# A change to a kernel

A Trainium2 kernel in raw Bass. Each change is traced through the code before it is run; then its result is given, and at the end why.

## The inputs

The reference program's inputs, by name, type and shape:

~~~text
L0_attn_a_x: float32 [2, 1024, 128]
L0_attn_a_W_qk: float32 [128, 2048]
L0_attn_a_W_out: float32 [1024, 128]
L0_attn_b_W_in: float32 [128, 512]
L0_attn_b_b_in: float32 [512]
L0_attn_b_conv_w: float32 [256, 3]
L0_attn_b_conv_b: float32 [256]
L0_attn_b_W_dt: float32 [256, 64]
L0_attn_b_b_dt: float32 [64]
L0_attn_b_W_B: float32 [256, 64]
L0_attn_b_b_B: float32 [64]
L0_attn_b_W_C: float32 [256, 64]
L0_attn_b_b_C: float32 [64]
L0_attn_b_W_si: float32 [64, 256]
L0_attn_b_b_si: float32 [256]
L0_attn_b_D: float32 [256]
L0_attn_b_W_out: float32 [256, 128]
L0_attn_b_b_out: float32 [128]
L0_ffn_gate_w: float32 [128, 16]
L0_ffn_gate_b: float32 [16]
L0_ffn_shared_wg: float32 [128, 64]
L0_ffn_shared_wu: float32 [128, 64]
L0_ffn_shared_wd: float32 [64, 128]
L0_ffn_experts_wg: float32 [16, 128, 64]
L0_ffn_experts_wu: float32 [16, 128, 64]
L0_ffn_experts_wd: float32 [16, 64, 128]
~~~

## The kernel

This version passes the check below. Parts that the changes do not touch are left out, as marked.

~~~python
from contextlib import ExitStack
import concourse.bass as bass
from concourse import mybir
FP32 = mybir.dt.float32
F32R = mybir.dt.float32r
BF16 = mybir.dt.bfloat16
I32 = mybir.dt.int32
ALU = mybir.AluOpType
ACT = mybir.ActivationFunctionType
AX = mybir.AxisListType
P = 128
BATCH, SEQ, D = 2, 1024, 128
TOKENS = BATCH * SEQ
TILES = TOKENS // P
BANK = 512
GROUPS = TOKENS // BANK
PER = BANK // P
# ... lines 18 to 25 left out
INNER, STATE, TAPS = 256, 64, 3
# ... lines 27 to 31 left out
class Scope:
# ... lines 33 to 39 left out
    def sb(self, name, shape, dt=FP32):
        return self.stack.enter_context(self.nc.sbuf_tensor(f"{self.tag}_{name}", shape, dt))
    def ps(self, name, n=1):
        banks = [self.stack.enter_context(self.nc.psum_tensor(f"{self.tag}_{name}{i}", [P, BANK], FP32))
                 for i in range(n)]
        return banks if n > 1 else banks[0]
    def sem(self, name):
        return self.stack.enter_context(self.nc.semaphore(f"{self.tag}_{name}"))
# ... lines 48 to 56 left out
def scale_rows(dve, out, x, moments, rstd, done):
    for t in range(x.shape[1]):
        last = dve.tensor_scalar(out[:, t, :], x[:, t, :], moments[:, t, 0:1], rstd[:, t:t + 1], ALU.subtract, ALU.mult)
    last.then_inc(done, 1)
def layernorm_transposed(nc, s, k, load, banks, xn, sync_first, vector_first, gpsimd_work):
# ... lines 62 to 75 left out
    def norm(eng, n):
        eng.wait_ge(inverted, n + 1)
        scale_rows(eng, grp(xn, n), grp(k.x, n), grp(moments, n), cols(rstd, n), normed)
# ... lines 79 to 83 left out
    def high_part(act, n):
        act.wait_ge(transposed, n + 1)
        act.activation(k.xhi[:, n * BANK:(n + 1) * BANK], tp[n % EARLY][:, :], ACT.Copy).then_inc(high, 1)
    def low_part(dve, n):
        dve.wait_ge(high, n + 1)
        c = slice(n * BANK, (n + 1) * BANK)
        dve.tensor_tensor(k.xlo[:, c], tp[n % EARLY][:, :], k.xhi[:, c].bitcast(FP32), ALU.subtract).then_inc(low, 1)
    with nc.Block() as block:
        @block.sync
        def _(sp):
# ... lines 94 to 96 left out
        def _(pool):
            gpsimd_work(pool)
        @block.vector
        def _(dve):
            count = [0]
            def statistics(n):
# ... lines 103 to 107 left out
            for n in range(EARLY):
                statistics(n)
            for n in range(EARLY):
                invert(n)
                norm(dve, n)
            for n in range(EARLY, GROUPS):
                statistics(n)
# ... lines 115 to 120 left out
        def _(act):
# ... lines 122 to 128 left out
        def _(pe):
# ... lines 130 to 136 left out
    return later(norm), later(turn), later(high_part), later(low_part), low
# ... lines 138 to 150 left out
BURST_OF = [max(r for r, b in enumerate(BURSTS) if any(s == slot for s, _ in b)) for slot in range(NSLOT)]
# ... lines 152 to 168 left out
def attention(nc, k, w_qk, load_x, load_w_out):
    uses = ring_uses()
    number = {use: i for i, use in enumerate(uses)}
    with Scope(nc, "at") as s:
# ... lines 173 to 175 left out
        probs = s.sb("probs", [P, 2, NSLOT * BANK])
        sums = k.x[:, :, :].rearrange("p t d -> p (t d)").rearrange("p (l q) -> p l q", l=2)
# ... lines 178 to 180 left out
        w_hi = [s.sb(f"w_hi{i}", [P, 2, P], F32R) for i in range(2)]
        w_lo = [s.sb(f"w_lo{i}", [P, 2, P], F32R) for i in range(2)]
        inv = [s.sb(f"inv{h}", [P, BANK]) for h in range(2)]
# ... lines 184 to 189 left out
        after_query = s.sb("after_query", [P, BANK])
        ring = [s.stack.enter_context(nc.psum_tensor(f"at_ring{i}", [P, 2, BANK], FP32)) for i in range(3)]
# ... lines 192 to 221 left out
        def at_slot(slot, seg=0):
            return slot * BANK + P * sum(b - a for _, a, b in SLOTS[slot][:seg])
# ... lines 224 to 232 left out
        def split_w(pool, p):
            pool.wait_ge(w_loaded, 16 * (p + 1))
            wait(pool, proj_ready, 4 * (p - 1))
            pool.tensor_copy(w_hi[p % 2][:, :, :], w_raw[:, :, :]).then_inc(w_split, 1)
            pool.wait_ge(w_split, 2 * p + 1)
            pool.tensor_tensor(w_lo[p % 2][:, :, :], w_raw[:, :, :], w_hi[p % 2][:, :, :].bitcast(FP32),
                               ALU.subtract).then_inc(w_split, 1)
        def set_up(pool):
# ... lines 241 to 246 left out
            pool.affine_select(out=after_query[:, BANK - P:BANK], in_=after_query[:, BANK - P:BANK], compare_op=ALU.is_ge,
# ... lines 248 to 265 left out
        with nc.Block() as block:
            @block.sync
            def _(sp):
# ... lines 269 to 274 left out
            def _(pool):
                def add_up(unit, n):
# ... lines 277 to 282 left out
                    def add(a, b, left, right):
                        return pool.tensor_tensor(sums[:, :, a * P:b * P], left, right, ALU.add)
                    def more(a, b, slot, seg):
                        return add(a, b, sums[:, :, a * P:b * P], part(slot, seg, a, b))
                    if n == 0:
                        done = add(1, 4, part(0, 0, 1, 4), part(1, 0, 1, 4))
                    elif n == 1:
                        done = pool.tensor_copy(sums[:, :, 0:P], part(0, 0, 0, 1))
# ... lines 291 to 294 left out
                    elif n == 4:
                        done = add(4, 8, part(3, 0, 4, 8), part(4, 0, 4, 8))
# ... lines 297 to 317 left out
            def _(act):
                def keys_high(unit):
# ... lines 320 to 323 left out
                    bank = pair("K", unit)[:, :, :].rearrange("p h c -> p (h c)")
                    act.activation(k_t, bank, ACT.Copy).then_inc(kt_done, 1)
                    act.activation(kh[unit % 2][:, :], bank, ACT.Copy).then_inc(hi_done, 1)
                def queries_high(unit):
                    act.wait_ge(proj_ready, 2 * unit + 2)
                    bank = pair("Q", unit)[:, :, :].rearrange("p h c -> p (h c)")
                    act.activation(qh[unit % 2][:, :], bank, ACT.Copy).then_inc(hi_done, 1)
# ... lines 331 to 343 left out
                def exponentials(unit, slot):
# ... lines 345 to 348 left out
                    act.activation(probs[:, :, slot * BANK:(slot + 1) * BANK], pair("S", unit, slot)[:, :, :], ACT.Exp,
# ... lines 350 to 374 left out
            def _(dve):
                def queries_low(unit):
                    dve.wait_ge(hi_done, 2 * unit + 2)
                    bank = pair("Q", unit)[:, :, :].rearrange("p h c -> p (h c)")
                    dve.tensor_tensor(ql[unit % 2][:, :], bank, qh[unit % 2][:, :].bitcast(FP32), ALU.subtract)\
                       .then_inc(q_low, 1)
                def maxima(unit, m):
                    dve.wait_ge(max_ready, 2 * (NMAX * unit + m) + 2)
                    for i, a, b, at in MAX_FILLS[m]:
# ... lines 384 to 387 left out
                        for l in range(2):
                            sums_ps = pair("M", unit, m)[:, l, at:at + w]
                            last = dve.tensor_tensor_reduce(
                                out=sums_ps, in0=sums_ps, in1=after_query[:, BANK - w:BANK],
                                scale=1.0, scalar=MASKED, op0=ALU.add, op1=ALU.max,
# ... lines 393 to 398 left out
                def max_rows(unit):
                    dve.wait_ge(rows_ps_ready, 2 * unit + 2)
                    dve.tensor_tensor(m_rows[unit % 2][:, :].rearrange("r (i q) -> r i q", i=QT),
                                      misc[:, 0:P].unsqueeze(1).to_broadcast([P, QT, P]), bcast(neg_pick[:, :], P), ALU.mult)\
                       .then_inc(rows_done, 1)
                def scale_out(g, half):
                    dve.wait_ge(inv_done, 2 * g + half + 1)
                    dve.wait_ge(av_done, 2 * (NBURST * g + (NBURST if half else 1)))
                    at = (g // BATCH) * TOKENS + (g % BATCH) * SEQ + half * BANK
                    dve.tensor_tensor(k.attn_t[:, at:at + BANK], out_ps[:, :], inv[half][:, :], ALU.mult)\
# ... lines 409 to 442 left out
            def _(pe):
                def project(unit, what):
# ... lines 445 to 447 left out
                    for half in range(2):
                        at = (unit % BATCH) * SEQ + half * BANK
                        c, out = slice(at, at + BANK), pair(what, unit)[:, half, :]
                        pe.matmul(out, w_hi[p % 2][:, a, :], k.xhi[:, c], start=True, stop=False)
                        pe.matmul(out, w_hi[p % 2][:, a, :], k.xlo[:, c], start=False, stop=False)
                        last = pe.matmul(out, w_lo[p % 2][:, a, :], k.xhi[:, c], start=False, stop=True)
# ... lines 454 to 478 left out
                def scores(unit, slot):
# ... lines 480 to 485 left out
                    for seg, (j, a, b) in enumerate(SLOTS[slot]):
                        q, keys, o = slice(a * P, b * P), slice(j * P, (j + 1) * P), at_slot(slot, seg) - slot * BANK
                        to = [out[:, l, o:o + (b - a) * P] for l in range(2)]
                        for l in range(2):
                            pe.matmul(to[l], kh[u][rows(l), keys], qh[u][rows(l), q], start=True, stop=False)
                        for l in range(2):
                            pe.matmul(to[l], kh[u][rows(l), keys], ql[u][rows(l), q], start=False, stop=False)
                        for l in range(2):
                            pe.matmul(to[l], kl[u][rows(l), keys], qh[u][rows(l), q], start=False, stop=False)
                        for h in range(2 if a == j else 0):
                            for l in range(2):
                                pe.matmul(to[l][:, 0:P], mask2[rows(l), h, :], eye2[rows(l), h, :], start=False, stop=False)
                        for l in range(2):
                            last = pe.matmul(to[l], ones_r[rows(l), :], m_rows[u][rows(l), q], start=False, stop=True)
                            if seg + 1 == len(SLOTS[slot]):
                                last.then_inc(scores_ready, 1)
                def outputs(g, r):
# ... lines 503 to 507 left out
                    pe.wait_ge(exp_done, NSLOT * g + max(slot for slot, _ in BURSTS[r]) + 1)
# ... lines 509 to 518 left out
                def denominators(g, half):
# ... lines 520 to 523 left out
                    for l in range(2):
                        pe.matmul(misc[rows(l), :], ones[:, :], sums[:, l, half * BANK:(half + 1) * BANK],
# ... lines 526 to 566 left out
PREPARE = dict(statistics=-21, root=-17, norm=-16, residual=-15, turn=-14, high=-13,
               low=-13, logits=-10, sigmoid=-9, natural=-8, route1=-8, route2=-7, route3=-6, turn_w=-5, w_high=-5)
FINISH = dict(add_up=0, statistics=2, root=4, norm=4, turn=6, high=7, low=7)
SOURCE_TILES = [[-23, -22.8, -22.6, -22.4], [-20, -19, -18, -13.5], [-13.4, -9, -7.9, -7.8], [-4.9, -4.8, -4.7, -4.6]]
SOURCE_ADDED = [-22, -12.5, -5.5, -1.3]
SECOND = dict(norm=-5.8, turn=-4.5)
ORDER = ["source", "add_up", "sigmoid"] + [p for p in PREPARE if p != "sigmoid"]
def agenda(pieces, with_finish, tiles=False):
    found = []
    for n in range(GROUPS):
        for piece in pieces:
            if piece == "source":
                found += [(at, piece, n, t) for t, at in enumerate(SOURCE_TILES[n])] if tiles else \
                    [(SOURCE_ADDED[n], piece, n, 0)]
            if piece in PREPARE:
                at = PREPARE[piece] + STEPS * n
                if piece == "root" and n == 1:
# ... lines 584 to 590 left out
class GroupNorm:
    def __init__(self, s, tag):
        self.xn = s.sb(f"{tag}_xn", [P, PER, D])
        self.stats, self.moments = s.sb(f"{tag}_stats", [P, PER, 6]), s.sb(f"{tag}_moments", [P, PER, 2])
        self.sd, self.rstd = [s.sb(f"{tag}_{n}", [P, PER]) for n in ("sd", "rstd")]
        self.small, self.varied, self.rooted, self.normed, self.turned, self.high, self.low = [
            s.sem(f"{tag}_{n}") for n in ("small", "varied", "rooted", "normed", "turned", "high", "low")]
    def statistics(self, dve, n, x):
        row_statistics(dve, self.stats, self.moments, x, self.small, 2 * n, self.varied)
    def norm(self, dve, n, x):
        dve.wait_ge(self.rooted, n + 1)
        dve.reciprocal(self.rstd[:, :], self.sd[:, :]).then_inc(self.small, 1)
        dve.wait_ge(self.small, 2 * n + 2)
        wait(dve, self.turned, n)
        scale_rows(dve, self.xn, x, self.moments, self.rstd, self.normed)
    def low_part(self, dve, n, lo, hi, bank):
        dve.wait_ge(self.high, n + 1)
        dve.tensor_tensor(lo, bank[:, :], hi.bitcast(FP32), ALU.subtract).then_inc(self.low, 1)
    def root(self, act, n, eps):
        act.wait_ge(self.varied, n + 1)
        act.activation(self.sd[:, :], self.moments[:, :, 1], ACT.Sqrt, bias=eps[:, :]).then_inc(self.rooted, 1)
    def high_part(self, act, n, hi, bank):
        act.wait_ge(self.turned, n + 1)
        act.activation(hi, bank[:, :], ACT.Copy).then_inc(self.high, 1)
    def turn(self, pe, n, bank, ident):
        pe.wait_ge(self.normed, n + 1)
        for t in range(PER):
            last = pe.transpose(bank[:, t * P:(t + 1) * P], self.xn[:, t, :], ident[:, :])
        last.then_inc(self.turned, 1)
def mixture(nc, tag, k, f, source, source_ready=None, load_x=None, weights=None, next_norm=False, store=None, ahead_of=None, first=None):
    with Scope(nc, tag) as s:
        g_ps, u_ps, acc, misc = s.ps("g", RING), s.ps("u", RING), s.ps("acc"), s.ps("misc", 2)
        src_ps = [g_ps[0], g_ps[1], u_ps[0], u_ps[1]]
        gate = [s.sb(f"gate{r}", [P, BANK]) for r in range(BUFS)]
        prod = [s.sb(f"prod{r}", [P, BANK]) for r in range(BUFS)]
        hid = [s.sb(f"hid{r}", [P, BANK]) for r in range(BUFS)]
        wb = [s.sb(f"wb{r}", [P, BANK]) for r in range(SPREAD)]
        wb_loaded = [s.sem(f"wb_loaded{r}") for r in range(SPREAD)]
        g_ready, u_ready = s.sem("g_ready"), s.sem("u_ready")
        gated, weighted = s.sem("gated"), s.sem("weighted")
        hid_ready, down_done, acc_used, stored = s.sem("hid_ready"), s.sem("down_done"), s.sem("acc_used"), s.sem("stored")
        x_loaded = [s.sem(f"x_loaded{n}") for n in range(GROUPS if load_x else 0)]
        sourced, added, summed = s.sem("sourced"), s.sem("added"), s.sem("summed")
        before, after = first or GroupNorm(s, "before"), GroupNorm(s, "after") if next_norm else None
        early = 1 if first else 0
        score_t = s.sb("score_t", [EXPERTS, BANK])
        full = [P, PER, EXPERTS]
        sc, w = s.sb("sc", full), s.sb("w", full)
        top, at_top = s.sb("top", [P, PER, 8]), s.sb("at_top", [P, PER, 8], mybir.dt.uint32)
        at_f, share = s.sb("at_f", [P, 2, PER]), s.sb("share", [P, 2, PER])
        picked, parts = s.sb("picked", [P, 2, PER, EXPERTS]), s.sb("parts", [P, 2, PER, EXPERTS])
        den, rec = s.sb("den", [P, PER]), s.sb("rec", [P, PER])
        logit_ready, scored, nat_ready, nat_read = [s.sem(n) for n in ("logit_ready", "scored", "nat_ready", "nat_read")]
        route_step, w_ready, wt_ready, wt_done, wt_stored = [
            s.sem(n) for n in ("route_step", "w_ready", "wt_ready", "wt_done", "wt_stored")]
        wt_far = nc.dram_tensor(f"{tag}_wt_far", [2, EXPERTS, BANK], FP32)
        if weights:
            raw = {n: s.sb(f"raw_{n}", [P, EXPERTS + 2, INTER]) for n in ("wg", "wu")}
            gate_raw = s.sb("gate_raw", [P, EXPERTS])
            iota_i = s.sb("iota_i", full, I32)
            loaded, split, padded, low_split, iota_made = [
                s.sem(n) for n in ("loaded", "split", "padded", "low_split", "iota_made")]
        def grp(t, n):
            return t[:, n * PER:(n + 1) * PER, :]
        def cols(n):
# ... lines 656 to 662 stand in the diff
                while todo and todo[0][0] <= g:
                    emit(*todo.pop(0)[1:])
                if g == -1:
                    step(None)
            step(NSTEPS)
            for item in todo:
                emit(*item[1:])
        with nc.Block() as block:
            @block.tensor
            def _(pe):
                def up(out, hi, lo, st, n):
                    wh = hi[:, 2 * st:2 * st + 2, :].rearrange("p e i -> p (e i)")
                    wl = lo[:, 2 * st:2 * st + 2, :].rearrange("p e i -> p (e i)")
                    pe.matmul(out[:, :], wh, k.xhi[:, cols(n)], start=True, stop=False)
                    pe.matmul(out[:, :], wh, k.xlo[:, cols(n)], start=False, stop=False)
                    return pe.matmul(out[:, :], wl, k.xhi[:, cols(n)], start=False, stop=True)
                def down(g):
                    n, st = divmod(g, STEPS)
                    pe.wait_ge(hid_ready, g + 1)
                    if st == 0:
                        wait(pe, acc_used, n)
                    for t in range(PER):
                        last = pe.matmul(acc[:, t * P:(t + 1) * P], hid[g % BUFS][:, t * P:(t + 1) * P],
                                         f.wd[:, st, :], start=(st == 0 and t == 0), stop=(st == LAST),
                                         skip_group_check=True)
                    last.then_inc(down_done, 1)
                def step(g):
                    if g is None:
                        pe.wait_ge(added, 3 - early)
                        if weights:
                            pe.wait_ge(low_split, 3)
# ... lines 694 to 701 left out
                    if g == 1:
                        pe.wait_ge(added, GROUPS - early)
# ... lines 704 to 707 left out
                    if g == 0:
                        emit("logits", 1, "first")
                    if g > 1:
                        down(g - 2)
                def emit(piece, n, kind):
                    if piece == "source":
                        if source_ready and n == 0 and kind == 0:
                            source_ready(pe)
                        last = source(pe, n * PER + kind, src_ps[n][:, kind * P:(kind + 1) * P])
# ... lines 717 to 728 left out
                    elif piece == "logits" and (n != 1 or kind == "first"):
# ... lines 730 to 734 left out
                        pe.matmul(o, f.gate_hi[:, :], k.xhi[:, cols(n)], start=True, stop=False)
                        pe.matmul(o, f.gate_hi[:, :], k.xlo[:, cols(n)], start=False, stop=False)
                        pe.matmul(o, f.gate_lo[:, :], k.xhi[:, cols(n)], start=False, stop=True)\
# ... lines 738 to 751 left out
                interleave(("source", "turn", "logits", "natural", "turn_w"), emit, step, tiles=True)
            @block.scalar
            def _(act):
                def step(g):
                    if g is None or g == NSTEPS:
# ... lines 757 to 760 left out
                def emit(piece, n, kind):
                    norm = before if kind == "prepare" else after
                    if piece == "root":
                        norm.root(act, n, k.eps)
                        if ahead_of and n == 1 and norm is after:
                            ahead_of.split_high(act)
                        if n == 0 and norm is before:
                            act.preload_act_table_set("sigmoid_and_others")
                    elif piece == "high":
                        norm.high_part(act, n, k.xhi[:, cols(n)], misc[0])
                        if weights and n == 0 and norm is before:
# ... lines 772 to 776 left out
                        if n == 1 and norm is before:
# ... lines 778 to 787 left out
                interleave(("root", "high", "sigmoid", "w_high"), emit, step)
            @block.vector
            def _(dve):
# ... lines 791 to 795 left out
                def step(g):
                    if g is None or g == NSTEPS:
# ... lines 798 to 807 left out
                    dve.tensor_tensor(hid[r][:, :], left[:, :], u_ps[g % RING][:, :], ALU.mult).then_inc(hid_ready, 1)
                def emit(piece, n, kind):
                    norm = before if kind == "prepare" else after
                    if piece == "source":
                        dve.wait_ge(sourced, n + 1 - early)
                        if load_x:
                            dve.wait_ge(x_loaded[n], 16)
                        dve.tensor_tensor(grp(k.x, n), grp(k.x, n),
                                          src_ps[n][:, :].rearrange("p (t d) -> p t d", t=PER), ALU.add)\
                           .then_inc(added, 1)
                    elif piece == "statistics":
                        if norm is before:
                            dve.wait_ge(added, n + 1 - early)
                        else:
                            dve.wait_ge(acc_used, n + 1)
                        norm.statistics(dve, n, grp(k.x, n))
                    elif piece == "norm":
                        if norm is before:
                            wait(dve, summed, n)
                        norm.norm(dve, n, grp(k.x, n))
                        if ahead_of and n == 1 and norm is after:
                            ahead_of.split_low(dve)
                    elif piece == "low":
                        norm.low_part(dve, n, k.xlo[:, cols(n)], k.xhi[:, cols(n)], misc[0])
                        if weights and n == 0 and norm is before:
# ... lines 833 to 835 left out
                    elif piece == "route1":
# ... lines 837 to 846 left out
                        dve.tensor_tensor(den[:, :], top[:, :, 0], top[:, :, 1], ALU.add)
# ... lines 848 to 850 left out
                    elif piece == "route2":
                        dve.tensor_copy(at_f[:, :, :], at_top[:, :, 0:2].rearrange("p t r -> p r t"))
                        then(dve.reciprocal(rec[:, :], den[:, :]))
                        dve.tensor_tensor(share[:, :, :], top[:, :, 0:2].rearrange("p t r -> p r t"),
                                          rec[:, :].unsqueeze(1).to_broadcast([P, 2, PER]), ALU.mult)
                        then(dve.tensor_tensor(picked[:, :, :, :], f.iota[:, :, :].unsqueeze(1).to_broadcast([P, 2, PER, EXPERTS]),
                                               at_f[:, :, :].unsqueeze(3).to_broadcast([P, 2, PER, EXPERTS]), ALU.is_equal))
                    elif piece == "route3":
                        then(dve.tensor_tensor(parts[:, :, :, :], picked[:, :, :, :],
                                               share[:, :, :].unsqueeze(3).to_broadcast([P, 2, PER, EXPERTS]), ALU.mult))
                        wait(dve, wt_ready, n)
                        dve.tensor_tensor(w[:, :, :], parts[:, 0, :, :], parts[:, 1, :, :], ALU.add).then_inc(w_ready, 1)
# ... lines 863 to 867 left out
                    elif piece == "add_up":
                        dve.wait_ge(down_done, STEPS * (n + 1))
                        dve.wait_ge(summed, n + 1)
                        dve.tensor_tensor(grp(k.x, n), grp(k.xr, n),
                                          acc[:, :].rearrange("p (t d) -> p t d", t=PER), ALU.add).then_inc(acc_used, 1)
                interleave(("source", "statistics", "norm", "low", "route1", "route2", "route3", "add_up"),
                           emit, step)
            @block.gpsimd
            def _(pool):
# ... lines 877 to 884 left out
                def step(g):
                    if g is None or g == NSTEPS:
                        return
                    n, st = divmod(g, STEPS)
                    if st < LAST:
# ... lines 890 to 893 left out
                        pool.tensor_tensor(prod[g % BUFS][:, :], gate[g % BUFS][:, :], wb[q % SPREAD][:, :], ALU.mult)\
                            .then_inc(weighted, 1)
                def emit(piece, n, kind):
# ... lines 897 to 900 left out
                    pool.tensor_tensor(grp(k.xr, n), grp(k.x, n), before.xn[:, :, :], ALU.add).then_inc(summed, 1)
                interleave(("residual",), emit, step)
            if True:
                @block.sync
                def _(sp):
# ... lines 906 to 927 left out
                    for n in range(GROUPS + 1):
# ... lines 929 to 934 left out
                        if n and store is not None:
# ... lines 936 to 939 left out
                    if store is not None:
                        sp.wait_ge(stored, 16 * GROUPS)
class StateSpaceWeights:
    def __init__(self, s, ins):
        KT = INNER // P
        self.ins, self.loaded, self.w_in_loaded = ins, s.sem("ssm_loaded"), s.sem("ssm_w_in_loaded")
        self.scaled, self.split = s.sem("ssm_scaled"), s.sem("ssm_split")
        self.w_main, self.tap_row = s.sb("w_main", [P, INNER]), s.sb("tap_row", [P, INNER, TAPS])
        self.b_row, self.edge = s.sb("b_row", [2, INNER]), s.sb("edge", [2, INNER])
        wide = [P, TAPS + 1, INNER]
        self.w_raw, self.w_hi, self.w_lo = s.sb("w_raw", wide), s.sb("w_hi", wide, F32R), s.sb("w_lo", wide, F32R)
        self.b_in = s.sb("b_in", [P, 2 * KT])
        self.conv_w, self.conv_b, self.skip = s.sb("conv_w", [P, KT, TAPS]), s.sb("conv_b", [P, KT]), s.sb("skip", [P, KT])
# ... lines 953 to 958 left out
    def load(self, sp):
# ... lines 960 to 967 left out
        sp.dma_start(self.w_raw[:, TAPS, :], ins["W_in"][:, INNER:2 * INNER]).then_inc(self.w_in_loaded, 16)
        sp.dma_start(self.tap_row[:, :, :].rearrange("p c t -> p (c t)"),
                     ins["conv_w"].rearrange("c t -> (c t)").partition_broadcast(P)).then_inc(self.w_in_loaded, 16)
        dma(self.b_row[:, :], ins["b_in"][0:INNER].partition_broadcast(2))
        dma(self.b_in[:, :], col(ins["b_in"]))
        dma(self.conv_w[:, :, :], ins["conv_w"].rearrange("(c p) t -> p c t", p=P))
        dma(self.conv_b[:, :], col(ins["conv_b"]))
        dma(self.skip[:, :], col(ins["D"]))
        for n in ("dt", "B", "C"):
            dma(self.w_s[n][:, :, :], ins[f"W_{n}"].rearrange("(c p) n -> p c n", p=P))
            for b in range(BATCH):
                dma(self.b_s[n][b * STATE:(b + 1) * STATE, :], ins[f"b_{n}"].rearrange("(p a) -> p a", a=1))
        for b in range(BATCH):
            dma(self.w_si[b * STATE:(b + 1) * STATE, :], ins["W_si"])
        dma(self.b_si[:, :], col(ins["b_si"]))
        dma(self.w_out[:, :, :], ins["W_out"].rearrange("(c p) n -> p c n", p=P))
        dma(self.b_out[:, :], ins["b_out"].partition_broadcast(P))
        sp.wait_ge(self.loaded, self.count)
    def scale_taps(self, pool):
        pool.wait_ge(self.w_in_loaded, 16 * 3)
        for t in range(TAPS):
            pool.tensor_tensor(self.w_raw[:, t, :], self.w_main[:, :], self.tap_row[:, :, t], ALU.mult)\
                .then_inc(self.scaled, 1)
    def split_high(self, act):
        act.wait_ge(self.scaled, TAPS)
        act.activation(self.w_hi[:, :, :], self.w_raw[:, :, :], ACT.Copy).then_inc(self.split, 1)
    def split_low(self, dve):
        dve.wait_ge(self.split, 1)
        dve.tensor_tensor(self.w_lo[:, :, :], self.w_raw[:, :, :], self.w_hi[:, :, :].bitcast(FP32), ALU.subtract)
SETS = BATCH * (INNER // P)
SSM_USES = [("main", i) for i in range(SETS)] + [("gate", 0), ("gate", 1)] + \
# ... lines 999 to 1004 stand in the diff
    with Scope(nc, "ss") as s:
        ring, st_ps, turn_ps = s.ps("ring", SSM_BANKS), s.ps("st", 3), s.ps("turn")
        w_s, b_s, w_si, b_si, b_out = v.w_s, v.b_s, v.w_si, v.b_si, v.b_out
        used = [0]
        def room(n):
            used[0] += n
            return k.attn_t[:, used[0] - n:used[0]]
        sg = [room(TOKENS) for _ in range(KT)]
        xs = [room(TOKENS) for _ in range(KT)]
        sig = [room(BANK) for _ in range(2)]
        dt_t, decay, drive, state, y = [s.sb(n, [P, SEQ]) for n in ("dt_t", "decay", "drive", "state", "y")]
        rows = PER * BATCH
        y_c = s.sb("y_c", [P, 2, rows, STATE])
        yt = s.sb("yt", [P, SEQ])
        stats, moments = s.sb("stats", [P, 2, rows, 6]), s.sb("moments", [P, 2, rows, 2])
        sd, rstd = [s.sb(n, [P, 2, rows]) for n in ("sd", "rstd")]
        late = GroupNorm(s, "late")
        main_ready, main_sig, xs_done = s.sem("main_ready"), s.sem("main_sig"), s.sem("xs_done")
        gate_ready, gate_done = s.sem("gate_ready"), s.sem("gate_done")
        link, edged, summed_up = s.sem("link"), s.sem("edged"), s.sem("summed_up")
        ssm_ready, dt_done, skipped = s.sem("ssm_ready"), s.sem("dt_done"), s.sem("skipped")
        y_done, nat_ready = s.sem("y_done"), s.sem("nat_ready")
        varied, rooted, normed, yt_ready, yt_done = [
            s.sem(n) for n in ("varied", "rooted", "normed", "yt_ready", "yt_done")]
        out_ready, closed = s.sem("out_ready"), s.sem("closed")
        first_z, sourced, biased, added = s.sem("first_z"), s.sem("sourced"), s.sem("biased"), s.sem("added")
        number = {use: i for i, use in enumerate(SSM_USES)}
        def bank(what, i):
            if (what, i) not in number:
                return st_ps[1 + i - SETS]
            return ring[number[(what, i)] % SSM_BANKS]
        def bank_free(pe, what, i):
            if (what, i) not in number:
                pe.wait_ge(y_done, 2)
                return
            at = number[(what, i)] - SSM_BANKS
            if at >= 0:
                before, j = SSM_USES[at]
                pe.wait_ge({"main": xs_done, "gate": gate_done, "out": closed}[before], j + 1)
        def tile(i):
            h, j = divmod(i, SETS)
            return h, j // KT, j % KT
        def out_tile(i):
            h, j = divmod(i, SETS)
            return h, j % BATCH, j // BATCH
        def tokens(b, h):
            return slice(b * SEQ + h * BANK, b * SEQ + (h + 1) * BANK)
        def half(h):
            return slice(h * BANK, (h + 1) * BANK)
        first_x = k.x[:, 0:PER, :]
        last_x = k.x[:, LATE * PER:(LATE + 1) * PER, :]
        last_cols = slice(LATE * BANK, (LATE + 1) * BANK)
        with nc.Block() as block:
            @block.gpsimd
            def _(pool):
                pool.wait_ge(v.loaded, v.count)
                pool.wait_ge(late.normed, 1)
                each = b_out[:, :].unsqueeze(1).to_broadcast([P, TILES, D])
                pool.tensor_tensor(k.x[:, :, :], k.x[:, :, :], each, ALU.add).then_inc(biased, 1)
                for i in range(2 * SETS):
                    h, b, c = tile(i)
# ... lines 1066 to 1074 stand in the diff
            def _(pe):
                def main(i):
                    h, b, c = tile(i)
                    bank_free(pe, "main", i)
                    out = bank("main", i)
                    if b * 2 + h == LATE:
                        pe.wait_ge(late.low, 1)
                    for t in reversed(range(TAPS)):
                        back = TAPS - 1 - t
                        skip = 2 if h == 0 and back else 0
                        at = b * SEQ + h * BANK
                        o, r = out[:, skip:BANK], slice(at + skip - back, at + BANK - back)
                        hi, lo = [w[:, t, c * P:(c + 1) * P] for w in (v.w_hi, v.w_lo)]
                        pe.matmul(o, hi, k.xhi[:, r], start=(back == 0), stop=False, skip_group_check=True)
                        pe.matmul(o, hi, k.xlo[:, r], start=False, stop=False, skip_group_check=True)
                        last = pe.matmul(o, lo, k.xhi[:, r], start=False, stop=(t == 0), skip_group_check=True)
                    if i == 0:
                        pe.wait_ge(edged, 2)
                    if h == 0:
                        for part in (k.xhi, k.xlo):
                            pe.matmul(out[:, 1:2], v.w_raw[:, 1, c * P:(c + 1) * P], part[:, b * SEQ:b * SEQ + 1].bitcast(FP32),
                                      start=False, stop=False, skip_group_check=True)
                        last = pe.matmul(out[:, 0:2], v.edge[:, c * P:(c + 1) * P], k.ident[0:2, 0:2], start=False, stop=True,
                                         skip_group_check=True)
                    last.then_inc(main_ready, 1)
                def gate(i):
                    h, b, c = tile(i)
                    bank_free(pe, "gate", i)
                    out, r = bank("gate", i)[:, :], tokens(b, h)
                    hi, lo = [w[:, TAPS, c * P:(c + 1) * P] for w in (v.w_hi, v.w_lo)]
                    pe.matmul(out, hi, k.xhi[:, r], start=True, stop=False)
                    pe.matmul(out, hi, k.xlo[:, r], start=False, stop=False)
                    pe.matmul(out, lo, k.xhi[:, r], start=False, stop=True).then_inc(gate_ready, 1)
                def states(h):
                    if h:
                        pe.wait_ge(y_done, h)
                    for q, name in enumerate(("dt", "B", "C")):
                        for b in range(BATCH):
                            if q == 0:
                                pe.wait_ge(xs_done, SETS * h + KT * (b + 1))
                            for c in range(KT):
                                last = pe.matmul(st_ps[q][b * STATE:(b + 1) * STATE, :], w_s[name][:, c, :],
                                                 xs[c][:, tokens(b, h)], start=(c == 0), stop=(c == KT - 1))
                        last.then_inc(ssm_ready, 1)
                def turn_y(h):
                    pe.wait_ge(y_done, h + 1)
                    if h:
                        pe.wait_ge(yt_done, h)
                    else:
                        pe.wait_ge(late.low, 1)
                    for t in range(PER):
                        at = (h * PER + t) * P
                        last = pe.transpose(turn_ps[:, t * P:(t + 1) * P], y[:, at:at + P], k.ident[:, :])
                    last.then_inc(nat_ready, 1)
                def turn_back(h):
                    pe.wait_ge(normed, h + 1)
                    for t in range(PER):
                        last = pe.transpose(turn_ps[:, t * P:(t + 1) * P],
                                            y_c[:, h, 2 * t:2 * t + 2, :].rearrange("p b s -> p (b s)"), k.ident[:, :])
                    last.then_inc(yt_ready, 1)
                def outputs(half_of):
                    pe.wait_ge(yt_done, half_of + 1)
                    for i in range(SETS * half_of, SETS * (half_of + 1)):
                        h, b, c = out_tile(i)
                        bank_free(pe, "out", i)
# ... lines 1140 to 1145 stand in the diff
                    for t in range(PER):
                        last = source(pe, t, st_ps[0][:, t * P:(t + 1) * P])
                    last.then_inc(sourced, 1)
                main(0)
                main(1)
                late.turn(pe, 0, turn_ps, k.ident)
                main(2)
                main(3)
                gate(0)
                gate(1)
                states(0)
                main(4)
                turn_y(0)
                main(5)
                main(6)
                turn_back(0)
                main(7)
                outputs(0)
                states(1)
                first_source()
                turn_y(1)
                for i in range(2, 2 * SETS - 1):
                    gate(i)
# ... lines 1169 to 1174 stand in the diff
                    _, _, c = tile(i)
                    act.wait_ge(main_ready, i + 1)
                    if i == 0:
                        act.wait_ge(summed_up, 4)
                    wait(act, xs_done, i - 1)
                    act.activation(sig[i % 2], bank("main", i)[:, :], ACT.Sigmoid, bias=v.bias[:, c:c + 1])\
                       .then_inc(main_sig, 1)
                def use_gate(i):
                    h, b, c = tile(i)
                    act.wait_ge(gate_ready, i + 1)
                    act.activation(sg[c][:, tokens(b, h)], bank("gate", i)[:, :], ACT.Sigmoid,
                                   bias=v.b_in[:, KT + c:KT + c + 1]).then_inc(gate_done, 1)
                def steps(h):
                    act.wait_ge(ssm_ready, 3 * h + 1)
                    act.activation(dt_t[:, half(h)], st_ps[0][:, :], ACT.Sigmoid, bias=b_s["dt"][:, :])\
                       .then_inc(dt_done, 1)
                def root(h):
                    act.preload_act_table_set("sqrt_and_others")
                    act.wait_ge(varied, h + 1)
                    act.activation(sd[:, h, :], moments[:, h, :, 1], ACT.Sqrt, bias=k.eps[:, :]).then_inc(rooted, 1)
                    act.preload_act_table_set("sigmoid_and_others")
                def copy(h):
                    act.wait_ge(yt_ready, h + 1)
                    act.activation(yt[:, half(h)], turn_ps[:, :], ACT.Copy).then_inc(yt_done, 1)
                act.preload_act_table_set("sqrt_and_others")
                late.root(act, 0, k.eps)
                act.preload_act_table_set("sigmoid_and_others")
                act.wait_ge(v.loaded, v.count)
                use_main(0)
                use_main(1)
                late.high_part(act, 0, k.xhi[:, last_cols], turn_ps)
# ... lines 1206 to 1211 left out
                root(0)
# ... lines 1213 to 1217 left out
                root(1)
# ... lines 1219 to 1221 left out
                for i in range(SETS, 2 * SETS):
                    use_gate(i)
                act.preload_act_table_set("sqrt_and_others")
                first.root(act, 0, k.eps)
                act.preload_act_table_set("sigmoid_and_others")
            @block.vector
            def _(dve):
# ... lines 1229 to 1233 left out
                def edges():
                    taps = v.tap_row[0:2, :, :]
                    dve.scalar_tensor_tensor(out=v.edge[:, :], in0=taps[:, :, 1], scalar=k.ident[0:2, 0:1],
                                             in1=taps[:, :, 0], op0=ALU.mult, op1=ALU.add).then_inc(edged, 1)
                    dve.wait_ge(edged, 1)
                    dve.scalar_tensor_tensor(out=v.edge[:, :], in0=v.edge[:, :], scalar=-1.0, in1=v.b_row[:, :],
                                             op0=ALU.mult, op1=ALU.mult).then_inc(edged, 1)
                def biases():
                    w = v.conv_w
                    dve.tensor_tensor(v.bias[:, :], w[:, :, 0], w[:, :, 1], ALU.add).then_inc(summed_up, 1)
                    dve.wait_ge(summed_up, 1)
                    dve.tensor_tensor(v.bias[:, :], v.bias[:, :], w[:, :, 2], ALU.add).then_inc(summed_up, 1)
                    dve.wait_ge(summed_up, 2)
                    dve.tensor_tensor(v.bias[:, :], v.bias[:, :], v.b_in[:, 0:KT], ALU.mult).then_inc(summed_up, 1)
                    dve.wait_ge(summed_up, 3)
                    dve.tensor_tensor(v.bias[:, :], v.bias[:, :], v.conv_b[:, :], ALU.add).then_inc(summed_up, 1)
                    dve.wait_ge(summed_up, 4)
                def silu(i):
                    h, b, c = tile(i)
                    dve.wait_ge(main_sig, i + 1)
                    dve.scalar_tensor_tensor(out=xs[c][:, tokens(b, h)], in0=bank("main", i)[:, :], scalar=v.bias[:, c:c + 1],
                                             in1=sig[i % 2], op0=ALU.add, op1=ALU.mult).then_inc(xs_done, 1)
                def scan(h):
                    r = half(h)
                    dve.wait_ge(dt_done, h + 1)
                    dve.tensor_scalar(decay[:, r], dt_t[:, r], -1.0, 1.0, ALU.mult, ALU.add)
                    dve.wait_ge(ssm_ready, 3 * h + 2)
                    then(dve.scalar_tensor_tensor(out=drive[:, r], in0=st_ps[1][:, :], scalar=b_s["B"][:, :],
                                                  in1=dt_t[:, r], op0=ALU.add, op1=ALU.mult))
                    first = 0.0 if h == 0 else state[:, BANK - 1:BANK]
                    then(dve.tensor_tensor_scan(state[:, r], decay[:, r], drive[:, r], first, ALU.mult, ALU.add))
                    dve.wait_ge(ssm_ready, 3 * h + 3)
                    dve.scalar_tensor_tensor(out=y[:, r], in0=st_ps[2][:, :], scalar=b_s["C"][:, :],
                                             in1=state[:, r], op0=ALU.add, op1=ALU.mult).then_inc(y_done, 1)
                natural = turn_ps[:, :].rearrange("p (t s) -> p t s", s=STATE)
                def statistics(h):
                    dve.wait_ge(nat_ready, h + 1)
                    count[0] = row_statistics(dve, stats[:, h, :, :], moments[:, h, :, :], natural, link, count[0], varied)
                def norm(h):
                    dve.wait_ge(varied, h + 1)
                    then(dve.tensor_tensor(y_c[:, h, :, :], natural, bcast(moments[:, h, :, 0], STATE), ALU.subtract))
                    dve.wait_ge(rooted, h + 1)
# ... lines 1276 to 1293 stand in the diff
                biases()
                late.norm(dve, 0, last_x)
                silu(0)
                silu(1)
                late.low_part(dve, 0, k.xlo[:, last_cols], k.xhi[:, last_cols], turn_ps)
                silu(2)
                silu(3)
                scan(0)
                statistics(0)
                silu(4)
                norm(0)
                silu(5)
                silu(6)
                silu(7)
                for i in range(SETS):
                    add_out(i)
                for i in (0, 2):
                    multiply(i, KT).then_inc(first_z, 1)
                scan(1)
                statistics(1)
                norm(1)
                dve.wait_ge(sourced, 1)
                dve.wait_ge(biased, 1)
                dve.tensor_tensor(first_x, first_x, st_ps[0][:, :].rearrange("p (t d) -> p t d", t=PER), ALU.add)\
# ... lines 1318 to 1328 stand in the diff
    x_view = ins["attn_a_x"].rearrange("b (t p) d -> p (b t) d", p=P)
    out_view = out.rearrange("b (t p) d -> p (b t) d", p=P)
    def pick(prefix):
        return {n[len(prefix):]: a for n, a in ins.items() if n.startswith(prefix)}
    with Scope(nc, "all") as s:
        k = Box()
        k.x = s.sb("x", [P, TILES, D])
        k.xhi = s.sb("xhi", [P, TOKENS], F32R)
        k.xlo = s.sb("xlo", [P, TOKENS], F32R)
        k.ident = s.sb("ident", [P, P])
        k.eps = s.sb("eps", [P, 1])
        k.ident_made = ident_made = s.sem("ident_made")
        with nc.Block() as block:
            @block.gpsimd
            def _(pool):
                pool.memset(k.eps[:, :], EPS).then_inc(ident_made, 1)
                pool.memset(k.ident[:, :], 0.0).then_inc(ident_made, 1)
                pool.wait_ge(ident_made, 2)
                pool.affine_select(out=k.ident[:, :], in_=k.ident[:, :], compare_op=ALU.not_equal, fill=1.0,
                                   base=0, pattern=[[-1, P]], channel_multiplier=1)
        def load_x(sp, sems):
            for n in range(GROUPS):
                sp.dma_start(k.x[:, n * PER:(n + 1) * PER, :], x_view[:, n * PER:(n + 1) * PER, :])\
                  .then_inc(sems[n], 16)
        with Scope(nc, "a1") as a1:
            k.attn_t = a1.sb("attn_t", [P, PAIRS * BATCH * SEQ])
            k.room = a1.sb("room", [P, PAIRS * D])
            w_out_loaded = a1.sem("w_out_loaded")
            def load_w_out(sp):
                sp.dma_start(k.room[:, :].rearrange("r (p n) -> r p n", p=PAIRS),
                             ins["attn_a_W_out"].rearrange("(p r) n -> r p n", r=P)).then_inc(w_out_loaded, 16)
# ... lines 1360 to 1362 left out
def rest(nc, k, r, ins, pick, load_x, w_out_loaded, out_view):
    KT = INNER // P
# ... lines 1365 to 1372 left out
    f.wt = r.sb("wt", [EXPERTS, BANK])
# ... lines 1374 to 1384 left out
    with Scope(nc, "m2w") as w:
# ... lines 1386 to 1391 left out
        first = GroupNorm(w, "first")
        state_space(nc, k, ssm, z, ssm_out, first)
        mixture(nc, "m2", k, f, ssm_out, store=out_view, first=first)
# ... lines 1395 to 1409 left out
~~~

## The check

Each version is built for the chip and then run in the instruction-level simulator with its race detector on. The run must end, and the outputs must be finite and agree with the reference within bounds. A version can fail by a data race, a semaphore race, a deadlock, NaN or inf, wrong values, a read of memory that it has not written, or a refusal by the build. The simulator fills memory that was never written with NaN and refuses most reads of bytes that still belong to an earlier tile.

## Change 1, to the kernel above

~~~diff
--- before.py
+++ after.py
@@ -656,7 +656,7 @@
             return slice(n * BANK, (n + 1) * BANK)
         def interleave(pieces, emit, step, tiles=False):
             todo = [item for item in agenda(pieces, next_norm, tiles)
-                    if item[2] >= early or item[1] not in ("source", "statistics", "root", "norm")]
+                    if item[2] >= early or item[1] not in ("source", "statistics", "root")]
             for g in range(-1, NSTEPS):
                 if g >= 0:
                     step(g)
@@ -999,6 +999,7 @@
     [("main", SETS + i) for i in range(SETS)] + [("out", i) for i in range(SETS)] + \
     [("gate", i) for i in range(2, 2 * SETS)] + [("out", SETS + i) for i in range(2, SETS)]
 SSM_BANKS = 4
+WARM = 13
 def state_space(nc, k, v, z, source, first):
     KT = INNER // P
     LATE = GROUPS - 1
@@ -1066,9 +1067,9 @@
                     pool.wait_ge(xs_done, i + 1)
                     pool.tensor_scalar(z[c][:, tokens(b, h)], xs[c][:, tokens(b, h)], v.skip[:, c:c + 1],
                                        b_si[:, c:c + 1], ALU.mult, ALU.add).then_inc(skipped, 1)
-                for i in (1, 3, SETS, SETS + 2):
+                for i, n in ((1, 2), (3, 4), (SETS, SETS + 1), (SETS + 2, SETS + 2)):
                     h, b, c = out_tile(i)
-                    pool.wait_ge(closed, i + 1)
+                    pool.wait_ge(closed, n)
                     pool.wait_ge(gate_done, SETS * (h + 1))
                     pool.tensor_tensor(z[c][:, tokens(b, h)], z[c][:, tokens(b, h)], sg[c][:, tokens(b, h)], ALU.mult)
             @block.tensor
@@ -1140,6 +1141,9 @@
                         r = slice(b * STATE, (b + 1) * STATE)
                         pe.matmul(bank("out", i)[:, :], w_si[r, c * P:(c + 1) * P], yt[r, half(h)],
                                   start=True, stop=True).then_inc(out_ready, 1)
+                def busy(n):
+                    for _ in range(n):
+                        pe.matmul(turn_ps[:, :], v.w_hi[:, TAPS, 0:P], k.xhi[:, 0:BANK], start=True, stop=True)
                 def first_source():
                     pe.wait_ge(first_z, KT)
                     pe.wait_ge(dt_done, 2)
@@ -1169,6 +1173,7 @@
                 turn_back(1)
                 gate(2 * SETS - 1)
                 outputs(1)
+                busy(WARM)
             @block.scalar
             def _(act):
                 def use_main(i):
@@ -1276,18 +1281,19 @@
                     then(dve.reciprocal(rstd[:, h, :], sd[:, h, :]))
                     dve.tensor_tensor(y_c[:, h, :, :], y_c[:, h, :, :], bcast(rstd[:, h, :], STATE), ALU.mult)\
                        .then_inc(normed, 1)
-                def add_out(i):
+                def add_out(i, to=None):
                     h, b, c = out_tile(i)
                     r = tokens(b, h)
                     dve.wait_ge(out_ready, i + 1)
                     dve.wait_ge(skipped, SETS * (h + 1))
-                    dve.tensor_tensor(z[c][:, r], z[c][:, r], bank("out", i)[:, :], ALU.add).then_inc(closed, 1)
-                def multiply(i, gates):
+                    dve.tensor_tensor(z[c][:, r] if to is None else to, z[c][:, r], bank("out", i)[:, :], ALU.add)\
+                       .then_inc(closed, 1)
+                def multiply(i, gates, added_up=None):
                     h, b, c = out_tile(i)
                     r = tokens(b, h)
                     dve.wait_ge(closed, i + 1)
                     dve.wait_ge(gate_done, gates)
-                    return dve.tensor_tensor(z[c][:, r], z[c][:, r], sg[c][:, r], ALU.mult)
+                    return dve.tensor_tensor(z[c][:, r], z[c][:, r] if added_up is None else added_up, sg[c][:, r], ALU.mult)
                 late.statistics(dve, 0, last_x)
                 dve.wait_ge(v.loaded, v.count)
                 edges()
@@ -1318,11 +1324,12 @@
                    .then_inc(added, 1)
                 dve.wait_ge(added, 1)
                 first.statistics(dve, 0, first_x)
-                for i in range(SETS, 2 * SETS):
+                for i in (SETS, SETS + 2):
                     add_out(i)
                 for i in (SETS + 1, SETS + 3):
-                    multiply(i, 2 * SETS)
-                first.norm(dve, 0, first_x)
+                    add_out(i, bank("out", i)[:, :])
+                for i in (SETS + 1, SETS + 3):
+                    multiply(i, 2 * SETS, bank("out", i)[:, :])
 class Box:
     pass
 def hybrid_block_kernel(nc, ins, out):
~~~

### Trace

1. The hunks, in order.
 - `interleave`: "norm" leaves the exclusion list, so a mixture with `early` = 1 emits `norm` for n = 0.
 - `WARM = 13`: a constant.
 - GpSimd loop: pairs (i, n) give `closed` thresholds apart from i + 1.
 - PE: `busy(n)` writes `turn_ps`, reading `v.w_hi` and `k.xhi`; `busy(WARM)` follows `outputs(1)`.
 - `add_out(i, to=None)` may write into `to`; `multiply(i, gates, added_up=None)` may read from `added_up`.
 - DVE tail: `add_out` runs for 4 and 6, then for 5 and 7 into their PSUM banks, then `multiply` for 5 and 7; `first.norm` is gone.

2. Moved norm. Does somebody still raise `first.normed` before `turn` waits for it? In m2, `before` is `first` and `early` is 1, so DVE now emits `norm.norm(dve, 0, grp(k.x, 0))`. It waits `rooted` ≥ 1, raised by `first.root(act, 0, k.eps)` at the end of ACT's queue in state_space, and `grp(k.x, 0)` is the old `first_x`. `reciprocal` raises `small`; the wait is for 2, the same number as where the call stood before. `turned` is passed 0. The waits are kept with the call, since they live inside `GroupNorm.norm`.

3. Could `statistics` for n = 1 overwrite the single `moments` before norm 0 reads it? `norm` 0 stands at -16. Group 1's source is added at -12.5 (`SOURCE_ADDED[1]`), and its statistics need that sum, so they come later in the list. PE's `turn` 0 stands at -14, waiting for `normed` 1, and DVE's norm 0 needs nothing that PE produces in m2. No cycle shows. The other mixture has `early` = 0 and keeps its list.

4. `busy`. Thirteen matmuls write `turn_ps` with start and stop both set. Is anyone still reading that bank? ACT's `copy(1)` reads it and raises `yt_done`; `outputs(1)` waits `yt_done` ≥ 2 before `busy`. DVE's reads as `natural` precede `normed` 2, which `turn_back(1)` awaited. The operands are both F32R, 128 x 128 against 128 x 512, into one full bank. `w_hi` was written in the previous mixture and columns 0:512 of `xhi` are written by nobody here, `high_part` touching only `last_cols`. Nothing later in this block reads `turn_ps`. The matmuls write PSUM in issue order on PE, as the Trainium skill's PSUM page says. The bank is clear for them.

5. GpSimd thresholds. SETS is 2 * 2 = 4. DVE raises `closed` in this order: i = 0, 1, 2, 3 give 1 to 4; then i = 4 gives 5, i = 6 gives 6, i = 5 gives 7, i = 7 gives 8. GpSimd waits 2 for i = 1, 4 for i = 3, 5 for i = 4 and 6 for i = 6. Each threshold is reached only with that add's own increment, so the renumbering for GpSimd fits the new DVE order. PE's `bank_free` waits on `closed` go through ring uses 14 to 17 (gates 2 to 5), which follow outs 0 to 3 and ask for 1 to 4; those are unmoved.

6. Operands. `add_out(5, bank)` reads z from SBUF and one PSUM bank and writes FP32 to that same bank, element on element. `multiply` reads one PSUM bank and `sg` from SBUF. One PSUM input each, 4-byte output: legal. Banks: "out" 4 and 5 are absent from `SSM_USES`, so `bank` returns `st_ps[1]` and `st_ps[2]`; out 6 and 7 are ring uses 20 and 21, banks 0 and 1. No later PE matmul writes these, and `busy` goes to `turn_ps`.

7. DVE tail, by hand. The queue is add 4, add 6, add 5 (writes `st_ps[2]`), add 7 (writes ring bank 1), multiply 5, multiply 7. `multiply` still has `dve.wait_ge(closed, i + 1)`. For i = 5 that is `closed` ≥ 6. By step 5 the sixth increment belongs to add 6; add 5's own is the seventh. So does `multiply(5)` wait for the write it reads?

8. Other waits that might cover it. `dve.wait_ge(gate_done, 8)` is met by ACT's `use_gate(7)`, fed by PE's `gate(7)`, which is issued before `outputs(1)`; nothing in it descends from add 5. `add_out(7)` waits `out_ready` ≥ 8, raised by PE's out 7; its `bank_free` asks for gate 5 (use 17) through `gate_done` ≥ 6. That chain does not pass through add 5 either. `skipped` ≥ 8 comes from GpSimd behind `xs_done`. No wait remains that implies `closed` ≥ 7.

9. Does queue order on DVE suffice? The Trainium skill's VectorE page says the DRAIN does not make a same-engine read after write safe without a semaphore, although in its measurements one intervening DVE op removed the stale read. Here add 7 does intervene, so values may come out right, but nothing orders the two accesses. The kernel itself closes every such printed pair with a wait: `edges`, `biases` and `dve.wait_ge(added, 1)` wait on their own last write, while `scan` relies on the `then` after `drive` to cover `decay` issued earlier. Before the change, adds ran 4, 5, 6, 7 and `closed` ≥ 6 was add 5 itself.

10. `multiply(7)` waits `closed` ≥ 8, the increment of add 7, so that pair is ordered. The threshold slips for i = 5 only. It is no semaphore race: one engine raises `closed`, in queue order.

11. Weighing. The moved norm, the warm-up matmuls and the GpSimd thresholds close. What stays open is `multiply(5)` reading `st_ps[2]` behind a wait that add 6 already meets, on every schedule, since the increment order is fixed. The forecast is a report by the race detector of an unordered write and read of that PSUM bank on the Vector engine; wrong values are less likely because of the intervening add.

Verdict before the run: it fails with a data race (chance of passing: 8 in 100).

### Result

The version failed with a data race.

~~~text
RaceCondition: Single-core race (core 0)
READ(ss_st2) without proper synchronization with prior op WRITE(ss_st2) which is DVE instruction #1026, but this READ is only synchronized with DVE instructions through #1025.
Prior Instruction I-8760 : DVE TensorTensor wait:S[ss_skipped]>=8 out=[dt.float32@ss_st2_set:[[512, 128], [1, 512]]] in=[dt.float32@m2w_z0_set+1536:[[2048, 128], [1, 512]], dt.float32@ss_st2_set:[[512, 128], [1, 512]]] op=AluOpType.add  update:S[ss_closed]++1
Current Instruction I-8766 : DVE TensorTensor wait:S[ss_gate_done]>=8 out=[dt.float32@m2w_z0_set+1536:[[2048, 128], [1, 512]]] in=[dt.float32@ss_st2_set:[[512, 128], [1, 512]], dt.float32@a1_attn_t_set+1536:[[16384, 128], [1, 512]]] op=AluOpType.mult 
~~~

## Trying a fix

Step 7 found it. WRITE(ss_st2), #1026, is add 5; the READ is `multiply(5)`, whose `closed` ≥ 6 is met by add 6, consistent with #1025. Add 5 raises `closed` to 7, so the repair can supply that wait. Other printed thresholds fit, `multiply(7)` waiting for 8.

~~~diff
--- before.py
+++ after.py
@@ -1329,4 +1329,5 @@
                 for i in (SETS + 1, SETS + 3):
                     add_out(i, bank("out", i)[:, :])
+                dve.wait_ge(closed, 2 * SETS - 1)
                 for i in (SETS + 1, SETS + 3):
                     multiply(i, 2 * SETS, bank("out", i)[:, :])
~~~

With SETS = 4 the new wait asks for `closed` ≥ 7, which add 5 itself raises, so both its write of `ss_st2` and its read of z precede `multiply(5)`. All the adds stand before the wait in the queue and none depends on a multiply, so no deadlock arises. No memory or increment is added. The remaining risk is a hidden fault in the moved norm or in `busy`; both looked sound. Chance of passing: 91 in 100.

The patched version passed the check.

The run confirms that the added wait closes the reported pair and that no other fault shows; the patched version was not run on a chip. It cures the fault: `closed` ≥ 7 is add 5's own increment, so no order beyond that is added and nothing of the change is given up. "None depends on a multiply" is false: adds 4 to 7 wait for matmuls that PE issues after `first_source`, which waits for `first_z`, raised by multiplies 0 and 2. Those multiplies stand earlier in the DVE queue, so no deadlock follows.

## Why change 1 failed

The deciding rule is in the message: a read needs a wait or an explicit drain that covers its prior write. Before the change, the adds' order 4, 5, 6, 7 made `closed` ≥ i + 1 the increment of the add being read. The VectorE page asks for a semaphore too, but in its measurement one intervening DVE op removed the stale read. Add 7 intervenes here, so harm on a chip is not settled (not run).

The trace in hindsight. The forecast was right. Steps 5 and 7 decided it and hold, and step 8 rightly ruled out `gate_done`, `out_ready` and `skipped` as cover. Steps 3 and 4 rest partly on left-out lines: the rest of `agenda`, the other call of `mixture`, which would pass `ahead_of` and so have `split_high` run, and the call of `copy(1)`. The patched version keeps the moved norm, the `busy` matmuls and the GpSimd thresholds, so the check does not object to them together.

To carry over. When a change reorders instructions that increment a counting semaphore, recount for every waiter which increment now meets its threshold, including waits in helpers whose text did not change, such as `closed` ≥ i + 1 in `multiply`.
